# A change to a kernel

A Trainium2 kernel in Tile for eight cores. Each change is traced through the code before it is run; then its result is given, and at the end why.

## The inputs

From the reference program:

~~~python
kernel_name = 'mk_perceiver_d1_seqx_r8_c248aa'
~~~

The reference program's inputs, by name, type and shape, before any split over the cores:

~~~text
x: bfloat16 [1, 64, 512]
ctx_4096: bfloat16 [1, 6272, 512]
mask_BxSxS2_ff0: bfloat16 [1, 64, 6272]
L0_xattn_wq: bfloat16 [512, 4096]
L0_xattn_wk: bfloat16 [512, 1024]
L0_xattn_wv: bfloat16 [512, 1024]
L0_xattn_wo: bfloat16 [4096, 512]
L0_attn_w1: bfloat16 [512, 512]
L0_attn_w2: bfloat16 [512, 512]
L0_attn_b2: bfloat16 [512]
L0_attn_sparse_mask: bfloat16 [512, 512]
L0_ffn_W_res: bfloat16 [16, 512]
L0_ffn_W_pre: bfloat16 [4, 512]
L0_ffn_W_post: bfloat16 [4, 512]
L0_ffn_H_res_base: bfloat16 [4, 4]
L0_ffn_H_pre_base: bfloat16 [4]
L0_ffn_H_post_base: bfloat16 [4]
L0_ffn_gate: bfloat16 [1]
L0_ffn_W_branch: bfloat16 [128, 128]
~~~

## The kernel

This version passes the check below.

~~~python
import math
from contextlib import ExitStack
import ml_dtypes
import numpy as np
import concourse.bass as bass
from concourse import mybir
from concourse.masks import make_identity
F32 = mybir.dt.float32
BF = mybir.dt.bfloat16
ALU = mybir.AluOpType
ACT = mybir.ActivationFunctionType
AX = mybir.AxisListType
ALL = ("core_a", "core_b", "hbm")
SK = 6272
SL = SK // 8
TK = 128
NT = SL // TK
REM = SL - NT * TK
PIECES = ((0, 3), (3, 6))
COLS = ((0, 3 * TK), (3 * TK, NT * TK))
ITERS = 50
LN_EPS = 1e-5
RMS_EPS = 1.1920929e-07
SUM_HI_INV = 1.0 / 1e30
SUM_LO_INV = 1.0 / 1e-25
def input_shard_spec():
    return {
        "ctx_4096": (None, ALL, None),
        "mask_BxSxS2_ff0": (None, None, ALL),
        "L0_xattn_wq": (None, ALL),
        "L0_xattn_wo": (ALL, None),
        "L0_attn_w2": (ALL, None),
        "L0_attn_sparse_mask": (None, ALL),
    }
def _rope_tables():
    inv = 1.0 / 10000.0 ** (np.arange(0, 128, 2, dtype=np.float32) / 128.0)
    ang = np.arange(SK, dtype=np.float32)[:, None] * inv[None, :]
    c, s = np.cos(ang).T, np.sin(ang).T
    cos = np.concatenate([c, c], 0)
    sin = np.concatenate([s, -s], 0)
    return cos.astype(np.float32), sin.astype(np.float32)
def kernel(tc, ins, outs):
    nc = tc.nc
    pid = nc.sync.partition_id()
    cos, sin = _rope_tables()
    bf = ml_dtypes.bfloat16
    ktab = np.stack([np.stack([cos[:, r * SL:(r + 1) * SL], sin[:, r * SL:(r + 1) * SL]], 1) for r in range(8)])
    pos = (np.arange(8)[:, None] * SL + NT * TK + np.arange(REM)[None, :]).reshape(-1)
    rtab_d = nc.inline_tensor(np.ascontiguousarray(np.stack([cos[:, pos], sin[:, pos]], 1).astype(bf)), name="rope_r")
    ktab_d = nc.inline_tensor(ktab.astype(bf), name="rope_k")
    qs = 1.0 / math.sqrt(128.0)
    qtab = np.stack([np.tile(cos[:, None, :64], (1, 4, 1)), np.tile(sin[:, None, :64], (1, 4, 1))], 1) * qs
    qtab_d = nc.inline_tensor(np.ascontiguousarray(qtab.astype(np.float32)), name="rope_q")
    diag_d = nc.inline_tensor(np.tile(np.eye(32, dtype=np.float32), (4, 1)).astype(bf), name="diag32")
    x_in, ctx, mask = ins["x"], ins["ctx_4096"], ins["mask_BxSxS2_ff0"]
    wq, wk, wv, wo = (ins["L0_xattn_" + n] for n in ("wq", "wk", "wv", "wo"))
    with (
        tc.tile_pool(name="const", bufs=1) as cp,
        tc.tile_pool(name="work", bufs=1) as wp,
        tc.tile_pool(name="soft", bufs=3) as sp,
        tc.tile_pool(name="prob", bufs=8) as prp,
        tc.tile_pool(name="pso", bufs=1, space=bass.MemoryType.PSUM) as pso,
        ExitStack() as order,
        ExitStack() as banks,
    ):
        ps = banks.enter_context(tc.tile_pool(name="ps", bufs=3, space=bass.MemoryType.PSUM))
        x_sb = cp.tile([64, 512], BF, name="x_sb")
        ident = cp.tile([128, 128], BF, name="ident_sb")
        ctx_g = ((0, 1), (1, 2), (2, 3), (3, 6))
        ctx_sb = [cp.tile([TK, b - a, 512], BF, name=f"ctx_sb{a}") for a, b in ctx_g]
        ctx_r = cp.tile([REM, 512], BF, name="ctx_r")
        wk_sb = [cp.tile([128, 4, 256], BF, name=f"wk_sb{q}") for q in range(4)]
        wv_sb = [cp.tile([128, 4, 512], BF, name=f"wv_sb{q}") for q in range(2)]
        wkh_sb = cp.tile([128, 4, 128], BF, name="wkh_sb")
        wvh_sb = cp.tile([128, 4, 128], BF, name="wvh_sb")
        rtab_sb = cp.tile([128, 2, 128], BF, name="rtab_sb")
        wq_sb = cp.tile([128, 4, 512], BF, name="wq_sb")
        wo_sb = cp.tile([128, 4, 512], BF, name="wo_sb")
        ktab_sb = [cp.tile([128, 2, b - a], BF, name=f"ktab_sb{a}") for a, b in COLS]
        qtab_sb = cp.tile([128, 2, 4, 64], F32, name="qtab_sb")
        w1_sb = cp.tile([128, 4, 512], BF, name="w1_sb")
        w2_sb = cp.tile([64, 512], BF, name="w2_sb")
        smask_sb = cp.tile([128, 4, 64], BF, name="smask_sb")
        mask_sb = cp.tile([64, SL], BF, name="mask_sb")
        b2_sb = cp.tile([1, 512], BF, name="b2_sb")
        wf_sb = cp.tile([24, 512], BF, name="wf_sb")
        wb_sb = cp.tile([128, 128], BF, name="wb_sb")
        base_sb = cp.tile([64, 24], BF, name="base_sb")
        gate_sb = cp.tile([128, 1], BF, name="gate_sb")
        diag = cp.tile([128, 32], BF, name="diag")
        wk_r = wk.rearrange("(j p) n -> p j n", p=128)
        wv_r = wv.rearrange("(j p) n -> p j n", p=128)
        ktab_r = ktab_d[bass.ds(pid, 1), :, :, :].rearrange("o p a s -> p (o a) s")
        P0 = COLS[0][1]
        def load_ctx(k, queue=nc.sync):
            a, b = ctx_g[k]
            queue.dma_start(out=ctx_sb[k][:], in_=ctx[0, a * TK:b * TK, :].rearrange("(t p) c -> p t c", p=TK))
        make_identity(nc, ident[:])
        mhalf = cp.tile([128, 1], F32, name="mhalf")
        nc.gpsimd.memset(mhalf[:], -0.5)
        tl = cp.tile([128, 1], F32, name="tl")
        nc.vector.memset(tl[:], 0.0)
        warm_sb = cp.tile([128, 512], BF, name="warm_sb")
        nc.vector.memset(warm_sb[:], 0.0)
        load_ctx(0)
        load_ctx(1, nc.scalar)
        load_ctx(2)
        nc.scalar.dma_start(out=wk_sb[0][:], in_=wk_r[:, :, 0:256])
        nc.sync.dma_start(out=ktab_sb[0][:], in_=ktab_r[:, :, 0:P0])
        nc.scalar.dma_start(out=wk_sb[1][:], in_=wk_r[:, :, 256:512])
        nc.sync.dma_start(out=x_sb[:], in_=x_in[0])
        nc.scalar.activation(out=tl[:], in_=tl[:], func=ACT.Exp)
        for q in range(2, 4):
            nc.sync.dma_start(out=wk_sb[q][:], in_=wk_r[:, :, 256 * q:256 * q + 256])
        load_ctx(3)
        nc.sync.dma_start(out=ctx_r[:], in_=ctx[0, NT * TK:, :])
        for q in range(2):
            nc.sync.dma_start(out=wv_sb[q][:], in_=wv_r[:, :, 512 * q:512 * q + 512])
        nc.sync.dma_start(out=ktab_sb[1][:], in_=ktab_r[:, :, P0:NT * TK])
        nc.sync.dma_start(out=mask_sb[:], in_=mask[0])
        nc.sync.dma_start(out=wq_sb[:], in_=wq.rearrange("(j p) n -> p j n", p=128))
        nc.sync.dma_start(out=qtab_sb[:], in_=qtab_d[:, :, :, :])
        nc.sync.dma_start(out=wkh_sb[:], in_=wk_r[:, :, bass.ds(pid * 128, 128)])
        nc.sync.dma_start(out=wvh_sb[:], in_=wv_r[:, :, bass.ds(pid * 128, 128)])
        nc.sync.dma_start(out=rtab_sb[:], in_=rtab_d[:, :, :])
        nc.sync.dma_start(out=w2_sb[:], in_=ins["L0_attn_w2"][:, :])
        nc.sync.dma_start(out=w1_sb[:], in_=ins["L0_attn_w1"].rearrange("(j p) n -> p j n", p=128))
        nc.sync.dma_start(out=smask_sb[:], in_=ins["L0_attn_sparse_mask"].rearrange("(j p) n -> p j n", p=128))
        nc.sync.dma_start(out=wo_sb[:], in_=wo.rearrange("(h p) n -> p h n", p=128))
        nc.sync.dma_start(out=wf_sb[0:16, :], in_=ins["L0_ffn_W_res"][:, :])
        nc.sync.dma_start(out=wf_sb[16:20, :], in_=ins["L0_ffn_W_pre"][:, :])
        nc.sync.dma_start(out=wf_sb[20:24, :], in_=ins["L0_ffn_W_post"][:, :])
        nc.sync.dma_start(out=wb_sb[:], in_=ins["L0_ffn_W_branch"][:, :])
        nc.sync.dma_start(out=b2_sb[:], in_=ins["L0_attn_b2"].rearrange("(o n) -> o n", o=1))
        nc.sync.dma_start(out=base_sb[:, 0:16], in_=ins["L0_ffn_H_res_base"].rearrange("(o a) b -> o (a b)", o=1).to_broadcast([64, 16]))
        nc.sync.dma_start(out=base_sb[:, 16:20], in_=ins["L0_ffn_H_pre_base"].rearrange("(o a) -> o a", o=1).to_broadcast([64, 4]))
        nc.sync.dma_start(out=base_sb[:, 20:24], in_=ins["L0_ffn_H_post_base"].rearrange("(o a) -> o a", o=1).to_broadcast([64, 4]))
        nc.sync.dma_start(out=gate_sb[:], in_=ins["L0_ffn_gate"].rearrange("(o a) -> o a", o=1).to_broadcast([128, 1]))
        nc.sync.dma_start(out=diag[:], in_=diag_d[:, :])
        def layernorm_stats(src, tag):
            n = len(src)
            st = wp.tile([64, n, nc.vector.BN_STATS_DIM], F32, name=tag + "_st")
            mv = wp.tile([64, nc.vector.BN_AGGR_DIM], F32, name=tag + "_mv")
            rstd = wp.tile([64, 1], F32, name=tag + "_rstd")
            for k in range(n):
                nc.vector.bn_stats(out=st[:, k, :], in_=src[k])
            nc.vector.bn_aggr(out=mv[:], in_=st[:])
            nc.vector.tensor_scalar(out=rstd[:], in0=mv[:, 1:2], scalar1=1e-5, scalar2=None, op0=ALU.add)
            nc.gpsimd.tensor_tensor(out=rstd[:], in0=rstd[:], in1=mhalf[:64], op=ALU.pow)
            return mv, rstd
        turn = [0]
        def small(shape, dt, name):
            turn[0] ^= 1
            return pso.tile(shape, dt, name=name, tag=f"o_ps{turn[0]}")
        def warm(n, w=512, into=None):
            pd = ps.tile([128, 512], F32, name="pd", tag="big") if into is None else into
            for _ in range(n):
                nc.tensor.matmul(pd[:, 0:w], lhsT=warm_sb[:, 0:128], rhs=warm_sb[:, 0:w], start=True, stop=True)
        ones1 = cp.tile([1, 64], F32, name="ones1")
        nc.gpsimd.memset(ones1[:], 1.0)
        epsc = cp.tile([1, 2], F32, name="epsc")
        nc.gpsimd.memset(epsc[:, 0:1], LN_EPS)
        nc.gpsimd.memset(epsc[:, 1:2], LN_EPS * RMS_EPS)
        wfT = cp.tile([128, 4, 26], BF, name="wfT")
        nc.gpsimd.memset(wfT[:, :, 24:25], 1.0 / 512.0)
        nc.gpsimd.memset(wfT[:, :, 25:26], -1.0 / 512.0)
        ones64 = cp.tile([128, 64], BF, name="ones64")
        nc.gpsimd.memset(ones64[:], 1.0)
        meanw2 = cp.tile([128, 1], BF, name="meanw2")
        nc.vector.memset(meanw2[:], (1.0 + RMS_EPS) / 512.0)
        meanw = cp.tile([128, 128], BF, name="meanw")
        nc.gpsimd.memset(meanw[:], 1.0 / 512.0)
        onesf = cp.tile([128, 1], F32, name="onesf")
        nc.vector.memset(onesf[:], 1.0)
        onesf2 = cp.tile([128, 128], F32, name="onesf2")
        nc.gpsimd.memset(onesf2[:], 1.0)
        identf = cp.tile([128, 128], F32, name="identf")
        nc.gpsimd.tensor_copy(out=identf[:], in_=ident[:])
        avg = cp.tile([128, 128], F32, name="avg")
        nc.vector.memset(avg[:], 1.0 / 256.0)
        K_l = [cp.tile([128, 8, b - a], BF, name=f"K_l{i}") for i, (a, b) in enumerate(COLS)]
        K_all = [cp.tile([128, 8, b - a], BF, name=f"K_all{i}") for i, (a, b) in enumerate(COLS)]
        V_l = [cp.tile([TK, b - a, 8, 128], BF, name=f"V_l{i}") for i, (a, b) in enumerate(PIECES)]
        V_all = [cp.tile([TK, b - a, 8, 132], BF, name=f"V_all{i}") for i, (a, b) in enumerate(PIECES)]
        maskT_l = cp.tile([TK, 2, 3, 64], BF, name="maskT_l")
        maskT = cp.tile([TK, 2, 8, 3, 64], BF, name="maskT")
        R_l = cp.tile([128, 5, REM], BF, name="R_l")
        R_in = cp.tile([128, 5, 8, REM], BF, name="R_in")
        V_rem = cp.tile([TK, 132], BF, name="V_rem")
        M_rem = cp.tile([TK, 64], BF, name="M_rem")
        K_rem = cp.tile([128, TK], BF, name="K_rem")
        nc.gpsimd.memset(V_rem[:], 1.0)
        nc.gpsimd.memset(R_l[:], 0.0)
        aw_l = cp.tile([128, 4, 64], BF, name="aw_l")
        aw = cp.tile([128, 4, 8, 64], BF, name="aw")
        part_l = [cp.tile([128, 128], BF, name=f"part_l{k}") for k in range(2)]
        part = [cp.tile([128, 8, 128], BF, name=f"part{k}") for k in range(2)]
        for v in V_all:
            nc.gpsimd.memset(v[:, :, :, 128:132], 1.0)
        ctxT = cp.tile([128, 4, NT * TK], BF, name="ctxT")
        def ctx_t(t):
            k = min(t, 3)
            pt = ps.tile([128, 4, TK], BF, name="ptc", tag="big") if t == 2 else small([128, 4, TK], BF, "ptc")
            for j in range(4):
                nc.tensor.transpose(pt[:, j, :], ctx_sb[k][:, t - ctx_g[k][0], j * 128:(j + 1) * 128], ident[:TK, :TK])
            copy = nc.vector.tensor_copy if t in (0, 2) else nc.scalar.copy
            copy(out=ctxT[:, :, t * TK:(t + 1) * TK], in_=pt[:])
        def ctx_rem():
            pt = small([128, 4, REM], BF, "ptr")
            for j in range(4):
                nc.tensor.transpose(pt[:, j, :], ctx_r[:, j * 128:(j + 1) * 128], ident[:REM, :REM])
            nc.scalar.copy(out=R_l[:, 0:4, :], in_=pt[:])
        qT = cp.tile([128, 4, 64], BF, name="qT")
        def qproj():
            pq = small([128, 4, 64], F32, "pq")
            for h in range(4):
                for j in range(4):
                    nc.tensor.matmul(pq[:, h, :], lhsT=wq_sb[:, j, h * 128:(h + 1) * 128], rhs=xnT[:, j, :], start=(j == 0), stop=(j == 3))
            qc = wp.tile([128, 4, 64], F32, name="qc")
            nc.scalar.copy(out=qc[:], in_=pq[:])
            qa = wp.tile([128, 4, 64], F32, name="qa")
            qb = wp.tile([128, 4, 64], F32, name="qb")
            nc.gpsimd.tensor_tensor(out=qa[:], in0=qc[:], in1=qtab_sb[:, 0], op=ALU.mult)
            for lo, hi in ((0, 64), (64, 0)):
                nc.vector.tensor_tensor(out=qb[lo:lo + 64], in0=qc[hi:hi + 64], in1=qtab_sb[hi:hi + 64, 1], op=ALU.mult)
            nc.vector.tensor_tensor(out=qT[:], in0=qa[:], in1=qb[:], op=ALU.add)
        order.enter_context(tc.manual_schedule())
        warm(4)
        for t in range(3):
            ctx_t(t)
            if t:
                warm(1, 128)
        xnT = cp.tile([128, 4, 64], BF, name="xnT")
        w2T = cp.tile([128, 4, 64], BF, name="w2T")
        mv, rstd = layernorm_stats([x_sb[:]], tag="lnx")
        xn = wp.tile([64, 512], BF, name="xn")
        nc.vector.tensor_scalar(out=xn[:], in0=x_sb[:], scalar1=mv[:, 0:1], scalar2=rstd[:], op0=ALU.subtract, op1=ALU.mult)
        groups = [list(range(8))]
        shared = [R_in[:], K_all[0][:], K_all[1][:], V_all[0][:], V_all[1][:], maskT[:], aw[:], part[0][:], part[1][:]]
        with tc.collective(replica_groups=groups, shared_outs=shared, sems=9) as cc:
            s_k0, s_k1, s_v0, s_v1, s_m, s_a, s_r, *s_p = cc.sems
            def kproj(pi, hp):
                a, b = COLS[pi]
                n = b - a
                pk = ps.tile([128, 2, 512], F32, name="pk", tag="big")
                step = TK if pi == 0 and hp == 0 else n
                for c in range(0, n, step):
                    for hh in range(2):
                        for j in range(4):
                            nc.tensor.matmul(pk[:, hh, c:c + step], lhsT=wk_sb[hp][:, j, hh * 128:(hh + 1) * 128],
                                             rhs=ctxT[:, j, a + c:a + c + step], start=(j == 0), stop=(j == 3))
                kb = sp.tile([128, 2, n], BF, name="kb", tag="kb")
                k1 = sp.tile([128, 2, n], BF, name="k1", tag="k1")
                nc.scalar.copy(out=kb[:], in_=pk[:, :, 0:n])
                ct = ktab_sb[pi][:, 0:1, :].to_broadcast([128, 2, n])
                dst = K_l[pi][:, hp * 2:hp * 2 + 2, :]
                nc.vector.tensor_tensor(out=dst, in0=kb[:], in1=ct, op=ALU.mult)
                for lo, hi in ((0, 64), (64, 0)):
                    st = ktab_sb[pi][hi:hi + 64, 1:2, :].to_broadcast([64, 2, n])
                    nc.vector.tensor_tensor(out=k1[lo:lo + 64], in0=kb[hi:hi + 64], in1=st, op=ALU.mult)
                nc.vector.tensor_tensor(out=dst, in0=dst, in1=k1[:], op=ALU.add)
            def vproj_parts(t):
                pv = ps.tile([TK, 1024], F32, name="pv", tag="big")
                for hv in range(2):
                    for j in range(4):
                        nc.tensor.matmul(pv[:, hv * 512:(hv + 1) * 512], lhsT=ctxT[:, j, t * TK:(t + 1) * TK],
                                         rhs=wv_sb[hv][:, j, :], start=(j == 0), stop=(j == 3))
                    if hv == 0:
                        yield
                nc.scalar.copy(out=V_l[t // 3][:, t % 3, :, :], in_=pv[:].rearrange("p (h d) -> p h d", h=8))
            def vproj(t):
                for _ in vproj_parts(t):
                    pass
            def remainder_tile():
                px = R_in[:].rearrange("p j r k -> p j (r k)")
                pr = ps.tile([128, 2, 512], F32, name="pr", tag="big")
                for j in range(4):
                    nc.tensor.matmul(pr[:, 0, 0:TK], lhsT=wkh_sb[:, j, :], rhs=px[:, j, :], start=(j == 0), stop=(j == 3))
                for j in range(4):
                    nc.tensor.matmul(pr[:, 1, 0:TK], lhsT=px[:, j, :], rhs=wvh_sb[:, j, :], start=(j == 0), stop=(j == 3))
                pmr = small([TK, 128], BF, "pmr")
                nc.tensor.transpose(pmr[:], px[:, 4, :], ident[:])
                kb = wp.tile([128, TK], BF, name="kbr")
                k1 = wp.tile([128, TK], BF, name="k1r")
                nc.scalar.copy(out=kb[:], in_=pr[:, 0, 0:TK])
                nc.scalar.copy(out=V_rem[:, 0:128], in_=pr[:, 1, 0:TK])
                nc.scalar.copy(out=M_rem[:], in_=pmr[:, 0:64])
                nc.gpsimd.tensor_tensor(out=K_rem[:], in0=kb[:], in1=rtab_sb[:, 0, :], op=ALU.mult)
                for lo, hi in ((0, 64), (64, 0)):
                    nc.gpsimd.tensor_tensor(out=k1[lo:lo + 64], in0=kb[hi:hi + 64], in1=rtab_sb[hi:hi + 64, 1, :], op=ALU.mult)
                nc.gpsimd.tensor_tensor(out=K_rem[:], in0=K_rem[:], in1=k1[:], op=ALU.add)
            def send_k(pi):
                return cc.remote_dma_broadcast_einops(K_all[pi][:], K_l[pi][:], remote_sem=(s_k0, s_k1)[pi], rearrange="R p S k -> S p R k")
            def send_v(pi):
                return cc.remote_dma_broadcast_einops(V_all[pi][:, :, :, 0:128], V_l[pi][:], remote_sem=(s_v0, s_v1)[pi], rearrange="R p t S d -> S p t R d")
            incs = {}
            for hp in range(4):
                kproj(0, hp)
                if hp == 2:
                    ctx_t(3)
                    ctx_t(4)
            ctx_t(5)
            ctx_rem()
            incs[0] = send_k(0)
            vproj(0)
            for hp in range(4):
                kproj(1, hp)
                if hp == 1:
                    turned = ps.tile([128, 1024], BF, name="turned", tag="big")
                    for n, (src, t) in enumerate([(mask_sb, t) for t in range(NT)] + [(xn, j) for j in range(4)] + [(w2_sb, j) for j in range(4)]):
                        nc.tensor.transpose(turned[:, 64 * n:64 * n + 64], src[:, t * 128:(t + 1) * 128], ident[:64, :64])
                    for dst, a, b in ((maskT_l[:].rearrange("p a t q -> p (a t q)"), 0, NT), (xnT[:].rearrange("p j t -> p (j t)"), NT, NT + 4), (w2T[:].rearrange("p j t -> p (j t)"), NT + 4, NT + 8)):
                        nc.scalar.copy(out=dst, in_=turned[:, 64 * a:64 * b])
                    nc.gpsimd.tensor_copy(out=R_l[0:64, 4, :], in_=mask_sb[:, NT * TK:])
                    incs[4] = cc.remote_dma_broadcast_einops(R_in[:], R_l[:], remote_sem=s_r, repeat="R p j k -> S p j R k")
                    inc_m = cc.remote_dma_broadcast_einops(maskT[:], maskT_l[:], remote_sem=s_m, repeat="R p a t q -> S p a R t q")
                if hp == 2:
                    qproj()
            incs[1] = send_k(1)
            vproj(1)
            vproj(2)
            cc.wait_inc(s_k0, incs[0], acquire=[K_all[0][:]])
            rm = wp.tile([128, 2], F32, name="rm")
            for hp in range(2):
                pc = small([128, TK], F32, f"pc{hp}")
                nc.tensor.matmul(pc[:], lhsT=qT[:, 2 * hp:2 * hp + 2, :], rhs=K_all[0][:, 0, 0:TK], start=True, stop=True)
                nc.vector.reduce_max(out=rm[:, hp:hp + 1], in_=pc[:], axis=AX.X)
            incs[2] = send_v(0)
            negc = cp.tile([128, 1], F32, name="negc")
            gl = [(pi, [divmod(4 * g + i, 3) for i in range(4)], g) for pi in range(2) for g in range(6)] + [None]
            LAST = len(gl) - 1
            def scores(grp):
                if grp is None:
                    keys, mk = [K_rem[:]], M_rem[:].unsqueeze(1)
                else:
                    pi, tiles, g = grp
                    keys = [K_all[pi][:, r, t * TK:(t + 1) * TK] for r, t in tiles]
                    mk = maskT[:, pi].rearrange("p r t q -> p (r t) q")[:, 4 * g:4 * g + 4, :]
                nt = len(keys)
                s_ps = ps.tile([TK, nt, 256], F32, name="s_ps", tag="big")
                for t in range(nt):
                    nc.tensor.matmul(s_ps[:, t, :], lhsT=keys[t], rhs=qT[:], start=True, stop=True)
                sm = sp.tile([TK, nt, 4, 64], F32, name="sm", tag="sm")
                nc.vector.tensor_tensor(out=sm[:], in0=s_ps[:].rearrange("p t (h q) -> p t h q", h=4), in1=mk.unsqueeze(2).to_broadcast([TK, nt, 4, 64]), op=ALU.add)
                p = prp.tile([TK, nt, 256], BF, name="p", tag="p")
                def exp():
                    nc.scalar.activation(out=p[:], in_=sm[:].rearrange("p t h q -> p t (h q)"), func=ACT.Exp, bias=negc[:TK], scale=1.0)
                return p, exp
            def av(i, grp, p):
                values = [V_rem[:, 0:129]] if grp is None else [V_all[grp[0]][:, t, r, 0:129] for r, t in grp[1]]
                for t, v in enumerate(values):
                    for hp in range(2):
                        nc.tensor.matmul(o_ps[hp][:, 0:129], lhsT=p[:, t, hp * 128:(hp + 1) * 128], rhs=v,
                                         start=(i == 0 and t == 0), stop=(i == LAST and t == len(values) - 1))
            ready = []
            pending = []
            def more():
                if len(ready) < len(gl):
                    if len(ready) == 6:
                        cc.wait_inc(s_k1, incs[1], acquire=[K_all[1][:]])
                    p, exp = scores(gl[len(ready)])
                    ready.append(p)
                    pending.append(exp)
            def flush():
                while pending:
                    pending.pop(0)()
            def exact_attention(project):
                def masked(keys, mk):
                    nt = len(keys)
                    s_ps = ps.tile([TK, nt, 256], F32, name="s_ps", tag="big")
                    for t in range(nt):
                        nc.tensor.matmul(s_ps[:, t, :], lhsT=keys[t], rhs=qT[:], start=True, stop=True)
                    sm = sp.tile([TK, nt, 4, 64], F32, name="sm", tag="sm")
                    nc.vector.tensor_tensor(out=sm[:], in0=s_ps[:].rearrange("p t (h q) -> p t h q", h=4), in1=mk.unsqueeze(2).to_broadcast([TK, nt, 4, 64]), op=ALU.add)
                    return sm[:].rearrange("p t h q -> p t (h q)")
                def piece(pi, r):
                    keys = [K_all[pi][:, bass.ds(r, 1), t * TK:(t + 1) * TK].rearrange("p o k -> p (o k)") for t in range(3)]
                    return masked(keys, maskT[:, pi, bass.ds(r, 1), :, :].rearrange("p o t q -> p (o t) q"))
                def remainder():
                    return masked([K_rem[:]], M_rem[:].unsqueeze(1))
                def highest(smf, nt):
                    for t in range(nt):
                        nc.vector.tensor_tensor(out=top[:], in0=top[:], in1=smf[:, t, :], op=ALU.max)
                def weigh(smf, values):
                    nt = len(values)
                    nc.vector.tensor_tensor(out=smf, in0=smf, in1=mall[:].unsqueeze(1).to_broadcast([TK, nt, 256]), op=ALU.subtract)
                    p = prp.tile([TK, nt, 256], BF, name="p", tag="p")
                    nc.scalar.activation(out=p[:], in_=smf, func=ACT.Exp)
                    for t, v in enumerate(values):
                        for hp in range(2):
                            nc.tensor.matmul(o_ps[hp][:, 0:129], lhsT=p[:, t, hp * 128:(hp + 1) * 128], rhs=v, start=False, stop=False)
                top = wp.tile([TK, 256], F32, name="top")
                nc.vector.memset(top[:], -3.0e38)
                with tc.For_i(0, 8, 1) as r:
                    for pi in range(2):
                        highest(piece(pi, r), 3)
                highest(remainder(), 1)
                m2 = wp.tile([128, 2], F32, name="m2")
                tt = ps.tile([128, 2, TK], F32, name="tt", tag="big")
                for hp in range(2):
                    nc.tensor.matmul(tt[:, hp, :], lhsT=top[:, 128 * hp:128 * hp + 128], rhs=identf[:TK, :TK], start=True, stop=True)
                nc.vector.tensor_reduce(out=m2[:], in_=tt[:], axis=AX.X, op=ALU.max)
                mb = ps.tile([TK, 2, 128], F32, name="mb", tag="big")
                mall = wp.tile([TK, 256], F32, name="mall")
                for hp in range(2):
                    dm = wp.tile([128, 128], F32, name="dm", tag="dm")
                    nc.vector.tensor_scalar(out=dm[:], in0=identf[:], scalar1=m2[:, hp:hp + 1], scalar2=None, op0=ALU.mult)
                    nc.tensor.matmul(mb[:, hp, :], lhsT=onesf2[:, 0:TK], rhs=dm[:], start=True, stop=True)
                nc.vector.tensor_copy(out=mall[:], in_=mb[:].rearrange("p a b -> p (a b)"))
                for hp in range(2):
                    nc.tensor.matmul(o_ps[hp][:, 0:129], lhsT=warm_sb[:, 0:128], rhs=warm_sb[:, 0:129], start=True, stop=False)
                with tc.For_i(0, 8, 1) as r:
                    for pi in range(2):
                        weigh(piece(pi, r), [V_all[pi][:, t, bass.ds(r, 1), 0:129].rearrange("p o d -> p (o d)") for t in range(3)])
                weigh(remainder(), [V_rem[:, 0:129]])
                for hp in range(2):
                    nc.tensor.matmul(o_ps[hp][:, 0:129], lhsT=warm_sb[:, 0:128], rhs=warm_sb[:, 0:129], start=False, stop=True)
                project(False)
            v3 = vproj_parts(3)
            next(v3)
            cc.wait_inc(s_m, inc_m, acquire=[maskT[:]])
            more()
            pcm = small([128, 2], F32, "pcm")
            nc.tensor.matmul(pcm[:], lhsT=avg[:], rhs=rm[:], start=True, stop=True)
            nc.vector.tensor_reduce(out=negc[:], in_=pcm[:], axis=AX.X, op=ALU.add, negate=True)
            next(v3, None)
            pw = small([128, 4, 64], F32, "pw")
            for s in range(4):
                for j in range(4):
                    nc.tensor.matmul(pw[:, s, :], lhsT=w1_sb[:, j, s * 128:(s + 1) * 128], rhs=w2T[:, j, :], start=(j == 0), stop=(j == 3))
            aw_f = wp.tile([128, 4, 64], F32, name="aw_f")
            aw_h = wp.tile([128, 4, 64], BF, name="aw_h")
            aw_m = wp.tile([128, 64], F32, name="aw_m")
            nc.vector.tensor_tensor(out=aw_f[:], in0=pw[:], in1=smask_sb[:], op=ALU.mult)
            nc.gpsimd.tensor_copy(out=aw_h[:], in_=aw_f[:])
            flush()
            more()
            eg = wp.tile([128, 1], F32, name="eg")
            g1 = wp.tile([128, 1], F32, name="g1")
            gg = cp.tile([128, 1], F32, name="gg")
            omg = cp.tile([128, 1], F32, name="omg")
            nc.scalar.activation(out=eg[:], in_=gate_sb[:], func=ACT.Exp, scale=-1.0)
            nc.gpsimd.tensor_scalar(out=g1[:], in0=eg[:], scalar1=1.0, scalar2=None, op0=ALU.add)
            nc.vector.reciprocal(out=gg[:], in_=g1[:])
            nc.gpsimd.tensor_scalar(out=omg[:], in0=gg[:], scalar1=-1.0, scalar2=1.0, op0=ALU.mult, op1=ALU.add)
            base = cp.tile([64, 24], F32, name="base")
            nc.gpsimd.tensor_copy(out=base[:], in_=base_sb[:])
            cc.wait_inc(s_r, incs[4], acquire=[R_in[:]])
            flush()
            more()
            pam = small([128, 64], F32, "pam")
            for s in range(4):
                nc.tensor.matmul(pam[:], lhsT=meanw[:], rhs=aw_h[:, s, :], start=(s == 0), stop=(s == 3))
            nc.scalar.copy(out=aw_m[:], in_=pam[:])
            flush()
            v4, v5 = vproj_parts(4), vproj_parts(5)
            for v in (v4, v5):
                if v is v5:
                    remainder_tile()
                next(v)
                more()
                next(v, None)
                flush()
                more()
                flush()
            incs[3] = send_v(1)
            nc.gpsimd.tensor_tensor(out=aw_l[:], in0=aw_f[:], in1=aw_m[:].unsqueeze(1).to_broadcast([128, 4, 64]), op=ALU.subtract)
            inc_a = cc.remote_dma_broadcast_einops(aw[:], aw_l[:], remote_sem=s_a, repeat="R p s t -> S p s R t")
            o_ps = [pso.tile([128, 512], F32, name=f"o_ps{i}", tag=f"o_ps{i}") for i in range(2)]
            cc.wait_inc(s_v0, incs[2], acquire=[V_all[0][:]])
            for i, grp in enumerate(gl):
                if i == 6:
                    cc.wait_inc(s_v1, incs[3], acquire=[V_all[1][:]])
                av(i, grp, ready[i])
                more()
                flush()
            def project(check):
                OT = [wp.tile([128, 2, 64], BF, name=f"OT{i}", tag=f"OT{i}") for i in range(2)]
                rec = wp.tile([128, 2], F32, name="rec", tag="rec")
                on = [wp.tile([128, 128], BF, name=f"on{i}", tag=f"on{i}") for i in range(2)]
                bad = None
                for hp in range(2):
                    nc.vector.reciprocal(out=rec[:, hp:hp + 1], in_=o_ps[hp][:, 128:129])
                nc.scalar.mul(out=on[1][:], in_=o_ps[1][:, 0:128], mul=rec[:, 1:2])
                nc.vector.tensor_scalar(out=on[0][:], in0=o_ps[0][:, 0:128], scalar1=rec[:, 0:1], scalar2=None, op0=ALU.mult)
                if check:
                    inside = wp.tile([128, 2], F32, name="inside")
                    outside = wp.tile([128, 2], F32, name="outside")
                    nc.vector.tensor_scalar(out=inside[:], in0=rec[:], scalar1=SUM_HI_INV, scalar2=SUM_LO_INV, op0=ALU.max, op1=ALU.min)
                    nc.vector.tensor_tensor(out=outside[:], in0=inside[:], in1=rec[:], op=ALU.not_equal)
                warm(2, 256)
                for hp in range(2):
                    pt = ps.tile([128, 128], BF, name=f"pto{hp}", tag="big")
                    nc.tensor.transpose(pt[:], on[hp][:], ident[:])
                    copy = nc.scalar.copy if hp else nc.vector.tensor_copy
                    copy(out=OT[hp][:], in_=pt[:].rearrange("p (h q) -> p h q", h=2))
                if check:
                    pg = ps.tile([1, 2], F32, name="pg", tag="big")
                    nc.tensor.matmul(pg[:], lhsT=onesf[:], rhs=outside[:], start=True, stop=True)
                    bad = wp.tile([1, 1], mybir.dt.int32, name="bad")
                    with nc.allow_low_precision("a count of at most 256"):
                        nc.vector.tensor_reduce(out=bad[:], in_=pg[:], axis=AX.X, op=ALU.add)
                pp = [ps.tile([128, 2, 64], F32, name=f"pp{k}", tag="big") for k in range(2)]
                for k in range(2):
                    for c in range(2):
                        for h in range(4):
                            nc.tensor.matmul(pp[k][:, c, :], lhsT=wo_sb[:, h, 256 * k + 128 * c:256 * k + 128 * c + 128], rhs=OT[h // 2][:, h % 2, :], start=(h == 0), stop=(h == 3))
                warm(2)
                nc.vector.tensor_copy(out=part_l[0][:], in_=pp[0][:].rearrange("p c t -> p (c t)"))
                nc.scalar.copy(out=part_l[1][:], in_=pp[1][:].rearrange("p c t -> p (c t)"))
                return bad
            bad = project(True)
            engines = [mybir.EngineType.PE, mybir.EngineType.DVE, mybir.EngineType.Activation, mybir.EngineType.Pool, mybir.EngineType.SP]
            nbad = nc.values_load(bad[0:1, 0:1], engines=engines, min_val=0, max_val=256)
            with tc.If(nbad > 0, preferred_fallthrough_block=True):
                exact_attention(project)
            inc_p = [cc.remote_dma_broadcast_einops(part[k][:], part_l[k][:], remote_sem=s_p[k], repeat="R p f -> S p R f") for k in range(2)]
            banks.close()
            pt1 = banks.enter_context(tc.tile_pool(name="pt1", bufs=1, space=bass.MemoryType.PSUM))
            def bank(shape, name, tag, dt=F32):
                return pt1.tile(shape, dt, name=name, tag=f"bank{tag}")
            pwf = bank([128, 4, 24], "pwf", 0, BF)
            for j in range(4):
                nc.tensor.transpose(pwf[:, j, :], wf_sb[:, j * 128:(j + 1) * 128], ident[:24, :24])
            nc.vector.tensor_copy(out=wfT[:, :, 0:24], in_=pwf[:])
            nc.scalar.activation(out=tl[:], in_=tl[:], func=ACT.Gelu)
            x1p = [small([128, 2, 64], F32, f"x1p{k}") for k in range(2)]
            for c in range(4):
                nc.tensor.matmul(x1p[c // 2][:, c % 2, :], lhsT=x_sb[:, 128 * c:128 * c + 128], rhs=ident[:64, :64], start=(c % 2 == 0), stop=False)
            pl = bank([64, 512], "pl", 0)
            ms = bank([128, 512], "ms", 1)
            pu = bank([128, 4, 64], "pu", 4)
            for s in range(4):
                nc.tensor.matmul(pu[:, s, :], lhsT=b2_sb[:, 128 * s:128 * s + 128], rhs=ones64[0:1, :], start=(s == 0), stop=False)
            nc.tensor.matmul(ms[:64, 0:1], lhsT=ones1[:], rhs=epsc[:, 0:1], start=True, stop=False)
            pcs = bank([64, 2, 128], "pcs", 2)
            for s in range(4):
                nc.tensor.matmul(pcs[:, 0, 0:24], lhsT=ones64[:], rhs=wfT[:, s, 0:24], start=(s == 0), stop=(s == 3))
            nc.tensor.matmul(pcs[:, 1, :], lhsT=ones64[:], rhs=wb_sb[:], start=True, stop=True)
            csum = cp.tile([64, 2, 128], F32, name="csum")
            nc.scalar.copy(out=csum[:, 0, 0:24], in_=pcs[:, 0, 0:24])
            nc.scalar.copy(out=csum[:, 1, :], in_=pcs[:, 1, :])
            py = [bank([64, 256], f"py{o}", 2 + o) for o in range(2)]
            pd = bank([128, 512], "pd2", 5)
            warm(1, into=pd)
            cc.wait_inc(s_a, inc_a, acquire=[aw[:]])
            x1b = [wp.tile([128, 2, 64], BF, name=f"x1b{k}") for k in range(2)]
            x1q = [wp.tile([128, 2, 64], BF, name=f"x1q{k}") for k in range(2)]
            def sum_of(k):
                for r in range(8):
                    nc.tensor.matmul(x1p[k][:].rearrange("p c t -> p (c t)"), lhsT=ident[:], rhs=part[k][:, r, :], start=False, stop=(r == 7))
                nc.vector.tensor_copy(out=x1b[k][:], in_=x1p[k][:])
                nc.scalar.activation(out=x1q[k][:], in_=x1p[k][:], func=ACT.Square)
            def mean_of(k):
                for c in range(2):
                    nc.tensor.matmul(pl[:, 28:29], lhsT=x1b[k][:, c, :], rhs=meanw[:, 0:1], start=(k == 0 and c == 0), stop=(k == 1 and c == 1))
            def square_of(k):
                for c in range(2):
                    nc.tensor.matmul(ms[:64, 0:1], lhsT=x1q[k][:, c, :], rhs=meanw[:, 0:1], start=False, stop=(k == 1 and c == 1))
            def sparse(s, o):
                nc.tensor.matmul(py[o][:], lhsT=x1b[s // 2][:, s % 2, :], rhs=aw[:, s, 4 * o:4 * o + 4, :].rearrange("p r t -> p (r t)"), start=(s == 0), stop=(s == 3))
            cc.wait_inc(s_p[0], inc_p[0], acquire=[part[0][:]])
            sum_of(0)
            cc.wait_inc(s_p[1], inc_p[1], acquire=[part[1][:]])
            sum_of(1)
            mean_of(0)
            sparse(0, 0)
            sparse(0, 1)
            sparse(1, 0)
            mean_of(1)
            square_of(0)
            sparse(1, 1)
            square_of(1)
            for o in range(2):
                sparse(2, o)
                sparse(3, o)
        m1 = wp.tile([64, 1], F32, name="m1")
        rs1 = wp.tile([64, 1], F32, name="rs1")
        nc.scalar.activation(out=m1[:], in_=pl[:, 28:29], func=ACT.Square)
        nc.vector.tensor_scalar(out=rs1[:], in0=ms[:64, 0:1], scalar1=m1[:], scalar2=LN_EPS, op0=ALU.subtract, op1=ALU.max)
        nc.gpsimd.tensor_tensor(out=rs1[:], in0=rs1[:], in1=mhalf[:64], op=ALU.pow)
        nc.tensor.matmul(ms[:64, 256:257], lhsT=ones1[:], rhs=epsc[:, 1:2], start=True, stop=False)
        warm(2, into=pd)
        yb = [wp.tile([64, 256], BF, name=f"yb{o}") for o in range(2)]
        for o in range(2):
            nc.scalar.copy(out=yb[o][:], in_=py[o][:])
        dr = wp.tile([64, 64], BF, name="dr")
        nc.vector.tensor_scalar(out=dr[:], in0=ident[:64, :64], scalar1=rs1[:], scalar2=None, op0=ALU.mult)
        ge = [wp.tile([128, 2, 64], F32, name=f"ge{k}") for k in range(2)]
        x2b = [wp.tile([128, 2, 64], BF, name=f"x2b{k}") for k in range(2)]
        x2q = [wp.tile([128, 2, 64], BF, name=f"x2q{k}") for k in range(2)]
        x2t = [wp.tile([128, 2, 64], F32, name=f"x2t{k}") for k in range(2)]
        for k in range(2):
            for c in range(2):
                nc.tensor.matmul(pu[:, 2 * k + c, :], lhsT=yb[k][:, 128 * c:128 * c + 128], rhs=dr[:], start=False, stop=(k == 1 and c == 1))
        warm(2, into=pd)
        for k in range(2):
            nc.scalar.activation(out=ge[k][:], in_=pu[:, 2 * k:2 * k + 2, :], func=ACT.Gelu)
        for k in range(2):
            nc.vector.tensor_tensor(out=x2b[k][:], in0=x1p[k][:], in1=ge[k][:], op=ALU.add)
        for k in range(2):
            nc.vector.tensor_tensor(out=x2q[k][:], in0=x2b[k][:], in1=x2b[k][:], op=ALU.mult)
        nc.scalar.activation(out=tl[:], in_=tl[:], func=ACT.Exp)
        for s in range(4):
            nc.tensor.matmul(pl[:, 0:26], lhsT=x2b[s // 2][:, s % 2, :], rhs=wfT[:, s, :], start=(s == 0), stop=(s == 3))
        for s in range(4):
            nc.tensor.matmul(ms[:64, 256:257], lhsT=x2q[s // 2][:, s % 2, :], rhs=meanw2[:, 0:1], start=False, stop=(s == 3))
        mm = wp.tile([64, 2], F32, name="mm")
        q2 = wp.tile([64, 1], F32, name="q2")
        var2 = wp.tile([64, 1], F32, name="var2")
        sc2 = wp.tile([64, 1], F32, name="sc2")
        rstd2 = wp.tile([64, 1], F32, name="rstd2")
        lg = wp.tile([64, 24], F32, name="lg")
        nc.vector.tensor_copy(out=mm[:], in_=pl[:, 24:26])
        nc.vector.tensor_tensor(out=q2[:], in0=mm[:, 0:1], in1=mm[:, 1:2], op=ALU.mult)
        nc.vector.tensor_scalar(out=var2[:], in0=ms[:64, 256:257], scalar1=q2[:], scalar2=LN_EPS * RMS_EPS, op0=ALU.add, op1=ALU.max)
        nc.gpsimd.tensor_tensor(out=sc2[:], in0=var2[:], in1=mhalf[:64], op=ALU.pow)
        nc.vector.scalar_tensor_tensor(out=lg[:], in0=csum[:, 0, 0:24], scalar=mm[:, 1:2], in1=pl[:, 0:24], op0=ALU.mult, op1=ALU.add)
        for k in range(2):
            nc.vector.tensor_tensor(out=x2t[k][:], in0=x1p[k][:], in1=ge[k][:], op=ALU.add)
        pz = bank([64, 4, 128], "pz", 2)
        for n in range(4):
            nc.tensor.matmul(pz[:, n, :], lhsT=x2b[n // 2][:, n % 2, :], rhs=wb_sb[:], start=True, stop=True)
        zq = wp.tile([64, 4, 128], F32, name="zq")
        x2 = wp.tile([64, 512], F32, name="x2")
        nc.scalar.copy(out=zq[:], in_=pz[:])
        x2l = [wp.tile([128, 2, 64], BF, name=f"x2l{k}") for k in range(2)]
        for k in range(2):
            nc.gpsimd.tensor_tensor(out=x2l[k][:], in0=x2t[k][:], in1=x2b[k][:], op=ALU.subtract)
        L = wp.tile([64, 4, 4], F32, name="L")
        T = wp.tile([64, 9, 4], F32, name="T")
        mx = wp.tile([64, 4], F32, name="mx")
        nc.vector.scalar_tensor_tensor(out=L[:].rearrange("p a b -> p (a b)"), in0=lg[:, 0:16], scalar=sc2[:], in1=base[:, 0:16], op0=ALU.mult, op1=ALU.add)
        nc.vector.tensor_reduce(out=mx[:], in_=L[:], axis=AX.X, op=ALU.max)
        nc.vector.tensor_tensor(out=T[:, 0:4], in0=L[:], in1=mx[:].unsqueeze(2).to_broadcast([64, 4, 4]), op=ALU.subtract)
        nc.vector.tensor_reduce(out=T[:, 8, :], in_=T[:, 0:4].rearrange("p i j -> p j i"), axis=AX.X, op=ALU.max)
        nc.vector.tensor_tensor(out=T[:, 4:8], in0=T[:, 0:4], in1=T[:, 8:9, :].to_broadcast([64, 4, 4]), op=ALU.subtract)
        EK = wp.tile([64, 5, 4], BF, name="EK")
        nc.scalar.activation(out=EK[:], in_=T[:, 4:9], func=ACT.Exp, scale=10.0)
        pra = bank([128, 2, 4], "pra", 3)
        prb = bank([128, 2, 5], "prb", 4)
        for g in range(2):
            sel = ident[:64, 32 * g:32 * g + 32]
            for i in range(4):
                nc.tensor.matmul(pra[32 * i:32 * i + 32, g, :], lhsT=sel, rhs=EK[:, 0:4, i], start=True, stop=True, tile_position=(0, 32 * i))
        for g in range(2):
            sel = ident[:64, 32 * g:32 * g + 32]
            for i in range(4):
                nc.tensor.matmul(prb[32 * i:32 * i + 32, g, 4:5], lhsT=sel, rhs=EK[:, 4:5, i], start=True, stop=True, tile_position=(0, 32 * i))
        for g in range(2):
            sel = ident[:64, 32 * g:32 * g + 32]
            for i in range(4):
                nc.tensor.matmul(prb[32 * i:32 * i + 32, g, 0:4], lhsT=sel, rhs=EK[:, i, :], start=True, stop=True, tile_position=(0, 32 * i))
        KA = wp.tile([128, 2, 4, 32], BF, name="KA")
        KB = [wp.tile([128, 4, 32], BF, name=f"KB{g}") for g in range(2)]
        vb = [wp.tile([128, 1], BF, name=f"vb{g}") for g in range(2)]
        va = [wp.tile([128, 1], BF, name=f"va{g}") for g in range(2)]
        dg = diag[:].unsqueeze(1).to_broadcast([128, 4, 32])
        for g in range(2):
            nc.vector.tensor_tensor(out=KA[:, g], in0=pra[:, g, 0:4].unsqueeze(2).to_broadcast([128, 4, 32]), in1=dg, op=ALU.mult)
        prs = wp.tile([128, 2, 4], F32, name="prs")
        v0 = wp.tile([128, 2], BF, name="v0")
        nc.scalar.copy(out=v0[:], in_=prb[:, :, 4])
        nc.scalar.copy(out=prs[:], in_=prb[:, :, 0:4])
        nc.gpsimd.tensor_tensor(out=KB[0][:], in0=prs[:, 0].unsqueeze(2).to_broadcast([128, 4, 32]), in1=dg, op=ALU.mult)
        nc.vector.tensor_tensor(out=KB[1][:], in0=prs[:, 1].unsqueeze(2).to_broadcast([128, 4, 32]), in1=dg, op=ALU.mult)
        r_a = [bank([128, 2], f"r_a{g}", g) for g in range(2)]
        r_b = [small([128, 2], F32, f"r_b{g}") for g in range(2)]
        af = wp.tile([128, 2], F32, name="af")
        bl = [wp.tile([128, 1], F32, name=f"bl{g}") for g in range(2)]
        def step(r, lhsT, src, dst):
            for g in range(2):
                nc.tensor.matmul(r[g], lhsT=lhsT(g), rhs=src[g], start=True, stop=True)
                with nc.allow_low_precision("scaling vectors feed bf16 matmuls"):
                    nc.vector.reciprocal(out=dst[g], in_=r[g])
        KAt = wp.tile([128, 2, 32, 4], BF, name="KAt")
        nc.gpsimd.tensor_copy(out=KAt[:], in_=KA[:].rearrange("p g i t -> p g t i"))
        def lA(g):
            return KA[:, g].rearrange("p i t -> p (i t)")
        def lAt(g):
            return KAt[:, g].rearrange("p t i -> p (t i)")
        def lB(g):
            return KB[g][:].rearrange("p i t -> p (i t)")
        acc = wp.tile([64, 4, 128], F32, name="acc")
        accs = wp.tile([128, 2, 128], F32, name="accs")
        hs = wp.tile([128, 2, 128], BF, name="hs")
        def side():
            h2 = wp.tile([64, 512], BF, name="h2")
            sc = {n: wp.tile([64, 2], F32, name=f"sc_{n}") for n in ("g", "o")}
            px = bank([64, 4, 128], "px", 5)
            for n in range(4):
                for k, half in enumerate((x2b, x2l)):
                    nc.tensor.matmul(px[:, n, :], lhsT=half[n // 2][:, n % 2, :], rhs=ident[:], start=(k == 0), stop=(k == 1))
                    yield
            nc.scalar.copy(out=x2[:], in_=px[:].rearrange("p n c -> p (n c)"))
            mr = wp.tile([64, 1], F32, name="mr")
            nc.gpsimd.tensor_scalar(out=rstd2[:], in0=var2[:], scalar1=LN_EPS * (1.0 - RMS_EPS), scalar2=None, op0=ALU.add)
            nc.gpsimd.tensor_tensor(out=rstd2[:], in0=rstd2[:], in1=mhalf[:64], op=ALU.pow)
            nc.gpsimd.tensor_tensor(out=mr[:], in0=mm[:, 1:2], in1=rstd2[:], op=ALU.mult)
            for n, f in (("g", gg), ("o", omg)):
                nc.gpsimd.tensor_tensor(out=sc[n][:, 0:1], in0=rstd2[:], in1=f[:64], op=ALU.mult)
                nc.gpsimd.tensor_tensor(out=sc[n][:, 1:2], in0=mr[:], in1=f[:64], op=ALU.mult)
            nc.scalar.activation(out=h2[:], in_=x2[:], func=ACT.Identity, bias=sc["g"][:, 1:2], scale=sc["g"][:, 0:1])
            L2 = wp.tile([64, 2, 4], F32, name="L2")
            m2 = wp.tile([64, 2], F32, name="m2")
            E = wp.tile([64, 2, 4], F32, name="E")
            rs = wp.tile([64, 2], F32, name="rs")
            H = wp.tile([64, 2, 4], F32, name="H")
            nc.vector.scalar_tensor_tensor(out=L2[:].rearrange("p a b -> p (a b)"), in0=lg[:, 16:24], scalar=sc2[:], in1=base[:, 16:24], op0=ALU.mult, op1=ALU.add)
            yield
            nc.vector.tensor_reduce(out=m2[:], in_=L2[:], axis=AX.X, op=ALU.max)
            yield
            nc.vector.tensor_tensor(out=L2[:], in0=L2[:], in1=m2[:].unsqueeze(2).to_broadcast([64, 2, 4]), op=ALU.subtract)
            nc.scalar.activation(out=E[:], in_=L2[:], func=ACT.Exp)
            yield
            yield
            nc.vector.tensor_reduce(out=rs[:], in_=E[:], axis=AX.X, op=ALU.add)
            yield
            nc.vector.reciprocal(out=rs[:], in_=rs[:])
            yield
            nc.vector.tensor_tensor(out=H[:], in0=E[:], in1=rs[:].unsqueeze(2).to_broadcast([64, 2, 4]), op=ALU.mult)
            yield
            zs = wp.tile([64, 4, 128], F32, name="zs")
            for n in range(4):
                nc.scalar.mul(out=zs[:, n, :], in_=zq[:, n, :], mul=H[:, 0, n:n + 1])
            ym = wp.tile([64, 128], F32, name="ym")
            nc.scalar.mul(out=ym[:], in_=csum[:, 1, :], mul=mr[:])
            y = wp.tile([64, 128], F32, name="y")
            ya = wp.tile([64, 2, 128], F32, name="ya")
            nc.gpsimd.tensor_tensor(out=ya[:], in0=zs[:, 0:2], in1=zs[:, 2:4], op=ALU.add)
            nc.gpsimd.tensor_tensor(out=y[:], in0=ya[:, 0], in1=ya[:, 1], op=ALU.add)
            nc.gpsimd.tensor_scalar(out=y[:], in0=y[:], scalar1=rstd2[:], scalar2=None, op0=ALU.mult)
            nc.gpsimd.tensor_tensor(out=y[:], in0=y[:], in1=ym[:], op=ALU.add)
            yd = wp.tile([64, 4, 128], F32, name="yd")
            hb = wp.tile([64, 512], F32, name="hb")
            hbx = wp.tile([64, 512], F32, name="hbx")
            nc.scalar.activation(out=hb[:], in_=x2[:], func=ACT.Identity, bias=sc["o"][:, 1:2], scale=sc["o"][:, 0:1])
            for n in range(4):
                nc.scalar.mul(out=yd[:, n, :], in_=y[:], mul=H[:, 1, n:n + 1])
            nc.gpsimd.tensor_tensor(out=hbx[:], in0=hb[:], in1=x2[:], op=ALU.add)
            nc.gpsimd.tensor_tensor(out=acc[:].rearrange("p n c -> p (n c)"), in0=hbx[:], in1=yd[:].rearrange("p n c -> p (n c)"), op=ALU.add)
            for g in range(2):
                for i in range(4):
                    nc.sync.dma_start(out=hs[32 * i:32 * i + 32, g, :], in_=h2[32 * g:32 * g + 32, i * 128:i * 128 + 128])
            for g in range(2):
                nc.sync.dma_start(out=accs[:, g, :], in_=acc[32 * g:32 * g + 32])
        work = side()
        for it in range(ITERS):
            last = it == ITERS - 1
            step([r[:, 0:1] for r in r_a], lA, [v0[:, g:g + 1] for g in range(2)] if it == 0 else [v[:] for v in vb], [v[:] for v in va])
            step([r[:, 0:1] for r in r_b], lB, [v[:] for v in va], [v[:] for v in (bl if last else vb)])
            next(work, None)
        for g in range(2):
            nc.tensor.matmul(r_a[g][:, 1:2], lhsT=lAt(g), rhs=vb[g][:], start=True, stop=True)
        po = [bank([128, 128], f"po{g}", 2 + g) for g in range(2)]
        hsb = [wp.tile([128, 128], BF, name=f"hsb{g}") for g in range(2)]
        ob = wp.tile([128, 2, 128], BF, name="ob")
        nc.vector.tensor_scalar(out=hsb[0][:], in0=hs[:, 0], scalar1=bl[0][:], scalar2=None, op0=ALU.mult)
        nc.vector.tensor_scalar(out=hsb[1][:], in0=hs[:, 1], scalar1=bl[1][:], scalar2=None, op0=ALU.mult)
        for g in range(2):
            nc.vector.reciprocal(out=af[:, g:g + 1], in_=r_a[g][:, 1:2])
        for g in range(2):
            nc.tensor.matmul(po[g][:], lhsT=lAt(g), rhs=hsb[g][:], start=True, stop=True)
            nc.vector.scalar_tensor_tensor(out=ob[:, g], in0=po[g][:], scalar=af[:, g:g + 1], in1=accs[:, g], op0=ALU.mult, op1=ALU.add)
            nc.sync.dma_start(out=outs[0][0].flatten().rearrange("(g p c) -> p g c", g=2, c=128)[:, g], in_=ob[:, g])
~~~

## The check

Each version is built for the chip and then run in the instruction-level simulator with its race detector on. The run must end, and the outputs must be finite and agree with the reference within bounds. A version can fail by a data race, a semaphore race, a deadlock, NaN or inf, wrong values, a read of memory that it has not written, or a refusal by the build. The simulator fills memory that was never written with NaN and refuses most reads of bytes that still belong to an earlier tile. Tile gives a tile its slot at its first write; tiles of one tag take their slots in the order in which the code first writes them, while other ready work may be reordered; a deadlock over slots is found when the kernel is built. The race detector takes semaphore waits and drains, with what follows from them, as order. Queue order serves between TensorE's matmuls and transposes, except in the row-tile case below; on another engine it does not order a compute instruction's write after an earlier compute instruction's read, whatever the distance. It also counts as data races, when nothing orders them, two engines on one PSUM bank and 32-partition quadrant, reads included; two matmuls from different row tiles of one tiling mode into one bank and quadrant; and two Pool instructions in which different Q7 cores both read or both write the same 16 partitions, the cores being counted from each operand's start partition. A wait on an engine's compute instruction covers its earlier compute instructions. Most reads of SBUF or PSUM bytes last written under another tensor's name are refused, padding included.

## Change 1, to the kernel above

~~~diff
--- before.py
+++ after.py
@@ -447,6 +447,7 @@
             nc.gpsimd.tensor_copy(out=base[:], in_=base_sb[:])
             cc.wait_inc(s_r, incs[4], acquire=[R_in[:]])
             flush()
+            remainder_tile()
             more()
             pam = small([128, 64], F32, "pam")
             for s in range(4):
@@ -455,8 +456,6 @@
             flush()
             v4, v5 = vproj_parts(4), vproj_parts(5)
             for v in (v4, v5):
-                if v is v5:
-                    remainder_tile()
                 next(v)
                 more()
                 next(v, None)
~~~

### Trace

1. Hunk 1 adds a call `remainder_tile()` after `cc.wait_inc(s_r, incs[4], acquire=[R_in[:]])` and `flush()`, ahead of the third `more()`. Hunk 2 removes `if v is v5: remainder_tile()` from the `v4`/`v5` loop. The moved body touches `pr` (tag "big", two banks), `pmr` (through `small`, tags o_ps0/o_ps1), `kbr`, `k1r`, `K_rem`, `V_rem`, `M_rem`, and reads `R_in`, `wkh_sb`, `wvh_sb`, `rtab_sb`. No shape or index changes, and the call still happens once.

2. Is `R_in` received before it is read? The call stands after the `s_r` wait that acquires `R_in[:]`, and `R_in` is filled by the broadcast assigned to `incs[4]`, traced in the `hp == 1` branch of the second `kproj` loop. The wait itself did not move and no wait left with hunk 2. The read stays behind its arrival.

3. Could an earlier read stall the eight cores on each other? Each core issues the `incs[4]` send before `send_k(1)`, long before this call. Nothing that feeds that send (`R_l`, `ctx_rem`, `mask_sb`) depends on `remainder_tile`. `send_v(1)`, now later relative to it, feeds only `s_v1`, which is waited on at `i == 6`. No cross-core cycle forms.

4. Local operands: `wkh_sb`, `wvh_sb` and `rtab_sb` are written by `nc.sync.dma_start` calls at the top. `V_rem` gets `memset(V_rem[:], 1.0)` early, so column 128 is written, and the scalar copy overwrites 0:128. These are ordinary tile accesses whose semaphores Tile generates. Every read has its writer under the same name.

5. Tags of `small`, counting `turn` from 0: ptc(t=0) 1, ptc(t=1) 0, t=2 uses "big", ptc(3) 1, ptc(4) 0, ptc(5) 1, ptr 0, pq 1, pc0 0, pc1 1, pcm 0, pw 1. Before the change pam took 0 and pmr 1; now pmr takes 0 and pam 1. Two calls either way, so x1p0 still gets 0 and x1p1 gets 1.

6. Does the swap give a bad slot hand-over? `pmr` follows `pcm`, whose last reader is the `negc` reduce, traced earlier. `pam` follows `pw`, whose reader is the `aw_f` multiply, also earlier. `o_ps[0]` then follows `pmr`, read by the `M_rem` copy, and `o_ps[1]` follows `pam`, read by the `aw_m` copy. All those readers precede the new first write in code order, so releases are reachable.

7. Stale PSUM contents: `pmr` is 128 bf16 columns fully written by the transpose, and only 0:64 is read. `pam` starts with `start=(s == 0)`, which by the Trainium skill's PSUM page clears the bits of the whole bank in the written quadrants. `pr` uses one bank per group (`pr[:, 0]`, `pr[:, 1]`), each with its own start, and only 0:TK is read. Nothing of the previous tile is seen.

8. "big" slots: three, each 4 KiB (2 banks), six banks plus two for `pso`, eight in all. Near the call: pv(3) finished by `next(v3, None)`; s_ps 0 and 1; then `pr`; s_ps 2; pv(4); s_ps 3. `pr` is freed by the `kb` and `V_rem` scalar copies, which wait only on its matmuls. Each s_ps is freed by the DVE add into `sm`. No holder waits on a later allocation.

9. `sm` has three buffers and `p` eight. `flush()` empties `pending` before the new call, so the exponentials precede its copies on ScalarE. `ready` is 2 at the call, 3 after the following `more()`, 5 after v4, 7 after v5. The `s_k1` wait at length 6 still falls in v5's second `more()`, and seven `p` tiles fit eight slots.

10. Pool neighbours: `base` copy, the four K_rem/k1 operations, then the `aw_l` subtraction. No Pool compute in the printed code lay between the old and new places, so the order of Pool computes is the same. The k1 halves and the final K_rem add have Tile-tracked dependencies through `k1` and `K_rem`. No Pool operand is in PSUM.

11. Consumers: `K_rem` and `M_rem` are used in the last `scores(None)`, `V_rem` in the last `av`, and all three again in `exact_attention`, all still later. Values are identical.

12. No fault was found. The riskiest new access is the earlier matmul and transpose read of `R_in`, closed by the `s_r` wait two lines above; next is the swapped `pmr`/`pam` bank, closed by the earlier `negc` and `aw_f` reads. The forecast is a pass.

Verdict before the run: it passes the check (chance of passing: 94 in 100).

### Result

The version passed the check.

## Why change 1 passed

A near version deadlocked:

~~~text
concourse.bass_interp.DeadlockException: Deadlock detected!
Tile pmr_724 (needed by I-725, InstMatmult from kernel.py::282) is waiting for a slot of tag 'o_ps1' of pool 'pso' (bufs=1); all of that tag's slots are held by o_ps1_679.
If the tiles on a line above must be live at the same time, raise bufs= for their tag or give some of them another tag.
Core 0, ins I-730, InstTensorCopy from kernel.py::287 deadlocked waiting for instruction I-725, InstMatmult from kernel.py::282 to complete in instruction I-730
Core 0, ins I-735, InstMatmult from kernel.py::353 deadlocked waiting for instruction I-725, InstMatmult from kernel.py::282 to start in instruction I-735
[cut]
~~~

From that version to this one:

~~~diff
--- before.py
+++ after.py
@@ -448,4 +448,5 @@
             cc.wait_inc(s_r, incs[4], acquire=[R_in[:]])
             flush()
+            remainder_tile()
             more()
             pam = small([128, 64], F32, "pam")
@@ -468,6 +469,4 @@
             cc.wait_inc(s_v0, incs[2], acquire=[V_all[0][:]])
             for i, grp in enumerate(gl):
-                if i == 2:
-                    remainder_tile()
                 if i == 6:
                     cc.wait_inc(s_v1, incs[3], acquire=[V_all[1][:]])
~~~

The place that could break most easily is the `pmr` tile inside `remainder_tile()`. It comes from `small`, which alternates the tags `o_ps0` and `o_ps1`. Those are also the tags of the two attention accumulators in `o_ps`, in a pool with `bufs=1`. The rule, shown by the code and the message, is that with `bufs=1` a second tile of a tag gets its slot only after the first is released.

Here the call stands just after the `s_r` wait and `flush()`, before `o_ps = [pso.tile(...)...]`. `pmr` takes tag `o_ps0` and `pam` takes `o_ps1`. Both are read out by scalar copies before the first `av` writes the accumulators.

In the near version the call sat at `if i == 2:` in the `av` loop. By then `pam` had taken `o_ps0`, so `pmr` drew `o_ps1`, and the message names `o_ps1_679` as the holder. That accumulator lives until `project` reads it, after the last `av`. That `av` needs `V_rem` and a `p` from `scores(None)`, hence `K_rem` and `M_rem`, all made by `remainder_tile()`. The blocked I-725 is the `pmr` transpose, since the message says that it needs `pmr_724`; I-730, five lines further down (287 against 282), is the `M_rem` copy.

The early read of `R_in` is covered by `acquire=[R_in[:]]`.

The trace in hindsight. The forecast was right. Steps 5 and 6 decided it: the recounted turns give `pmr` tag `o_ps0` and `pam` tag `o_ps1`, and `o_ps` follows both. The near run agrees with that count, since there `pam` came first and `pmr` landed on `o_ps1`.

Step 8 has one false phrase: the copies "wait only on its matmuls". The `V_rem` copy also follows `memset(V_rem[:], 1.0)`, which was issued long before, so the conclusion stands. The other numbers recount: `ready` of 2, 3, 5 and 7, and six banks plus two.

The pass settles the doubts about slot hand-over and the early `R_in` read for the simulator; a chip was not run. No step rested on left-out lines.

To carry over. When a helper that draws a PSUM tile from a tag shared with long-lived accumulators is moved, check that its call stays before those accumulators' first write, or after their last read, and recount the alternating tag it receives.
